# A change to a kernel

A Trainium2 kernel in Tile. Each change is traced through the code before it is run; then its result is given, and at the end why.

## The inputs

From the reference program:

~~~python
kernel_name = 'mk_flamingo_gated_d4_seqx_r4_a2a067'
~~~

The reference program's inputs, by name, type and shape:

~~~text
x: float32 [16, 128, 256]
ctx_1024: float32 [16, 128, 256]
fside_Bx1xSxS2_0: float32 [16, 1, 128, 128]
mask_BxSxS2_bk0: bool [16, 128, 128]
mask_BxS2_bk0: bool [16, 128]
g_xattn: float32 [4]
g_ffn: float32 [4]
L0_xattn_Wq: float32 [256, 256]
L0_xattn_bq: float32 [256]
L0_xattn_Wk: float32 [256, 256]
L0_xattn_bk: float32 [256]
L0_xattn_Wv: float32 [256, 256]
L0_xattn_bv: float32 [256]
L0_xattn_Wo: float32 [256, 256]
L0_xattn_bo: float32 [256]
L0_ffn_router_w: float32 [8, 256]
L0_ffn_gate_w: float32 [8, 704, 256]
L0_ffn_up_w: float32 [8, 704, 256]
L0_ffn_down_w: float32 [8, 256, 704]
L1_xattn_Wq: float32 [256, 256]
L1_xattn_bq: float32 [256]
L1_xattn_Wk: float32 [256, 256]
L1_xattn_bk: float32 [256]
L1_xattn_Wv: float32 [256, 256]
L1_xattn_bv: float32 [256]
L1_xattn_Wout: float32 [256, 256]
L1_xattn_bout: float32 [256]
L1_ffn_gate_w: float32 [8, 256]
L1_ffn_gate_bias: float32 [8]
L1_ffn_w1: float32 [8, 512, 256]
L1_ffn_w2: float32 [8, 256, 512]
L1_ffn_w3: float32 [8, 512, 256]
L1_ffn_sw1: float32 [512, 256]
L1_ffn_sw2: float32 [256, 512]
L1_ffn_sw3: float32 [512, 256]
L2_xattn_Wq: float32 [256, 256]
L2_xattn_bq: float32 [256]
L2_xattn_Wk: float32 [256, 256]
L2_xattn_bk: float32 [256]
L2_xattn_Wv: float32 [256, 256]
L2_xattn_bv: float32 [256]
L2_xattn_Wo: float32 [256, 256]
L2_xattn_bo: float32 [256]
L2_ffn_phi_w: float32 [2048, 256]
L2_ffn_phi_b: float32 [2048]
L2_ffn_expert_w: float32 [64, 256, 256]
L2_ffn_expert_b: float32 [64, 256]
L3_xattn_W_Q: float32 [256, 1024]
L3_xattn_W_K: float32 [256, 1024]
L3_xattn_W_V: float32 [256, 1024]
L3_xattn_W_O: float32 [1024, 256]
L3_ffn_Wq: float32 [256, 512]
L3_ffn_bq: float32 [512]
L3_ffn_bn_gamma: float32 [64]
L3_ffn_bn_beta: float32 [64]
L3_ffn_sub_key0: float32 [32, 32]
L3_ffn_sub_key1: float32 [32, 32]
L3_ffn_expert_down: float32 [256, 256]
L3_ffn_expert_up: float32 [256, 256]
~~~

## The kernel

This version passes the check below. Parts that the changes do not touch are left out, as marked.

~~~python
from contextlib import ExitStack
import numpy as np
import concourse.bacc as bacc
import concourse.bass as bass
import concourse.tile as tile
from concourse import mybir
from concourse._compat import with_exitstack
from concourse.bass_utils import run_bass_kernel_spmd
from concourse.masks import make_identity
F32 = mybir.dt.float32
I32 = mybir.dt.int32
BF16 = mybir.dt.bfloat16
# ... lines 13 to 15 left out
P = 128
B, S, D = 16, 128, 256
NH = 16
NG, GT = 4, 512
ENGINES = {mybir.EngineType.PE, mybir.EngineType.Activation, mybir.EngineType.DVE, mybir.EngineType.Pool}
# ... lines 21 to 23 left out
WSLOT = 4352
NBLK0 = B * S // P + 7
NBLK1 = 2 * B * S // P + 7
FEW0 = B * S // P + 4
FEW1 = 2 * B * S // P + 4
@with_exitstack
def flamingo_gated(ctx: ExitStack, tc: tile.TileContext, a, out):
    nc = tc.nc
    const = ctx.enter_context(tc.tile_pool(name="const", bufs=1))
    resid = ctx.enter_context(tc.tile_pool(name="resid", bufs=1))
    xtp = ctx.enter_context(tc.tile_pool(name="xtp", bufs=4))
    wp = ctx.enter_context(tc.tile_pool(name="wp", bufs=4))
    small = ctx.enter_context(tc.tile_pool(name="small", bufs=6))
    row = ctx.enter_context(tc.tile_pool(name="row", bufs=4))
    psum = ctx.enter_context(tc.tile_pool(name="psum", bufs=8, space=bass.MemoryType.PSUM))
    def bank(name):
        return psum.tile([P, 512], F32, tag="ps", name=name)
# ... lines 41 to 43 left out
    def load_x(b):
        nc.sync.dma_start(out=xb[b], in_=a["x"][b])
    gates = const.tile([P, 8], F32, name="gates")
    def load_gates():
        nc.sync.dma_start(out=gates[:, 0:4], in_=broadcast(a["g_xattn"], 4))
        nc.sync.dma_start(out=gates[:, 4:8], in_=broadcast(a["g_ffn"], 4))
        nc.scalar.activation(gates, gates, AF.Tanh)
    def gate_x(layer):
        return gates[:, layer : layer + 1]
    def gate_f(layer):
        return gates[:, 4 + layer : 5 + layer]
    ident = const.tile([P, P], F32, name="ident")
    make_identity(nc, ident)
    nhalf = const.tile([P, 1], F32, name="nhalf")
    nc.gpsimd.memset(nhalf, -0.5)
    ones = const.tile([P, P], F32, name="ones")
    nc.gpsimd.memset(ones, 1.0)
    before = const.tile([P, P], F32, name="before")
    nc.gpsimd.affine_select(
        out=before, in_=ones, compare_op=ALU.is_gt, fill=0.0, base=0, pattern=[[1, P]], channel_multiplier=-1
    )
    def counting(n, step, name):
        i = const.tile([P, n], I32, name=f"{name}i")
        nc.gpsimd.iota(i, pattern=[[step, n]], base=0, channel_multiplier=0)
        f = const.tile([P, n], F32, name=name)
        nc.vector.tensor_copy(f, i)
# ... lines 70 to 75 stand in the diff
    part = const.tile([P, 1], F32, name="part")
    nc.vector.tensor_copy(part, parti)
    pari = const.tile([P, 1], I32, name="pari")
# ... lines 79 to 81 left out
    nc.vector.tensor_scalar(parity[:, 0:1], parity[:, 1:2], -1.0, 1.0, ALU.mult, ALU.add)
    part1 = const.tile([P, 1], F32, name="part1")
    nc.vector.tensor_scalar(part1, part, 1.0, None, ALU.add)
# ... lines 85 to 88 left out
    normed = [tc.dram_tile([B * S, D], F32, name=f"normed{i}") for i in range(2)]
    spill = tc.dram_tile([B, P, 2048], F32, name="spill")
    results = [tc.dram_tile([(2 * B + n) * S, D], F32, name=f"results{i}") for i, n in enumerate((NBLK0, NBLK1))]
    def load_slot(src, cols, name, queue=nc.sync):
        t = wp.tile([P, WSLOT], F32, tag="w", name=name)
        queue.dma_start(out=t[:, 0:cols], in_=src)
        return t
    ctxp = ctx.enter_context(tc.tile_pool(name="ctxp", bufs=4))
    ctxT = {}
    def load_context(g):
        t = ctxp.tile([P, 2, GT], F32, tag="ctxT", name="ctxT")
        nc.sync.dma_start(out=t, in_=a["ctxT"][:, :, g * GT : (g + 1) * GT])
        ctxT[g] = t
    aw = {}
    def load_attention(layer, between=None):
# ... lines 104 to 114 stand in the diff
        for i in range(2):
# ... lines 116 to 125 stand in the diff
        nc.sync.dma_start(out=tgbo, in_=broadcast(a[f"bo{layer}"], D))
        if between is not None:
            between()
        for i, r, part in blocks:
            nc.sync.dma_start(
                out=wo[r], in_=part[:, 2560:3584].rearrange("p (c i m) -> p c i m", c=2, i=2)[:, :, i, :]
            )
        packed = {}
        for n, at in ((1, 3600), (0, 1024)):
# ... lines 135 to 141 left out
        nc.vector.tensor_scalar(bq, bqk[:, 0, :], 0.25, None, ALU.mult)
        nc.vector.tensor_scalar(tgbo, tgbo, gate_x(layer), None, ALU.mult)
        aw[layer] = dict(
            wq=packed[0], wk=packed[1], wv=t[:, 2048:2560].rearrange("p (c m) -> p c m", c=2), wo=wo,
# ... lines 146 to 156 stand in the diff
    def rsqrt(dst, src, eps):
        n = src.shape[-1]
        ve = small.tile([P, n], F32, tag=f"ve{n}", name="ve")
        nc.gpsimd.tensor_scalar(ve, src, eps, 1.0, ALU.add, ALU.mult)
        nc.gpsimd.tensor_tensor(dst, ve, nhalf.to_broadcast([P, n]), ALU.pow)
    def mean_rstd(src, eps=1e-5):
        st = small.tile([P, 6], F32, tag="st", name="st")
        nc.vector.bn_stats(out=st, in_=src)
# ... lines 165 to 169 left out
    def transposed(src, dst):
        pt = bank("pt")
        for c in range(2):
            nc.tensor.transpose(pt[:, c * P : (c + 1) * P], src[:, c * P : (c + 1) * P], ident)
        nc.scalar.copy(dst, pt[:, 0:256].rearrange("p (c t) -> p c t", c=2))
    class Norm:
        def __init__(self, into, keep=None, store=None):
            self.into, self.keep, self.store = into, keep, store
            self.known, self.rows, self.turned = {}, {}, {}
        def stats(self, b):
            self.known[b] = mean_rstd(xb[b])
        def apply(self, b):
            mv, rs = self.known.pop(b)
            xn = self.keep[b] if self.keep is not None else row.tile([P, D], F32, tag="xn", name="xn")
            nc.vector.tensor_scalar(xn, xb[b], mv[:, 0:1], rs, ALU.subtract, ALU.mult)
            if self.store is not None:
                nc.sync.dma_start(out=self.store[b * S : (b + 1) * S, :], in_=xn)
            self.rows[b] = xn
        def turn(self, b):
            transposed(self.rows.pop(b), self.into(b))
        def turn_to(self, b, ps):
            xn = self.rows.pop(b)
            for c in range(2):
                nc.tensor.transpose(ps[:, c * P : (c + 1) * P], xn[:, c * P : (c + 1) * P], ident)
            self.turned[b] = ps
        def take(self, b):
            nc.scalar.copy(self.into(b), self.turned.pop(b).rearrange("p (c t) -> p c t", c=2))
        def whole(self, b):
            self.stats(b)
            self.apply(b)
            self.turn(b)
    def in_groups(tiles, n, make):
        def into(b):
# ... lines 203 to 206 left out
    def add_gated(b, ps, gate):
        nc.vector.scalar_tensor_tensor(xb[b], ps, gate, xb[b], ALU.mult, ALU.add)
    def pipeline(n, *stages):
        for t in range(n + len(stages) - 1):
            for k, stage in enumerate(stages):
                if 0 <= t - k < n:
                    stage(t - k)
    def xattn64(layer, wqk, wvo, bias, after=()):
        G = 2
# ... lines 216 to 219 left out
        with ExitStack() as es:
            gp = es.enter_context(tc.tile_pool(name=f"qkv{layer}", bufs=2))
# ... lines 222 to 253 left out
            norm = Norm(in_groups(xnTs, G, lambda: gp.tile([P, 2, gt], F32, tag="xqT", name="xqT"))).whole
            def scores(b, half):
# ... lines 256 to 267 left out
                add, tiles = probs[b]
# ... lines 269 to 307 left out
            def output(b):
                oT = oTs.pop(b)
                po = bank("po")
                for k in range(8):
                    nc.tensor.matmul(po[:, 0:D], lhsT=oT[:, k, :], rhs=wo[:, k, :], start=(k == 0), stop=(k == 7))
                add_gated(b, po[:, 0:D], gate_x(layer))
            for t in range(B + 7 + len(after)):
                for half in range(2):
# ... lines 316 to 325 left out
                    if half == 0 and t < B:
                        norm(t)
# ... lines 328 to 330 left out
                    normalise(t - 4)
                if 0 <= t - 6 < B:
                    output(t - 6)
# ... lines 334 to 340 stand in the diff
        after, logits, take_logits, choose = after
        with ExitStack() as es:
            gp = es.enter_context(tc.tile_pool(name=f"qkv{layer}", bufs=2))
            ap = es.enter_context(tc.tile_pool(name=f"att{layer}", bufs=2))
            wq, wk, wo, bq, bk, tgbo = (w[k] for k in ("wq", "wk", "wo", "bq", "bk", "tgbo"))
            vbuf = []
            for n in range(3):
                v = gp.tile([P, 8, 48], F32, tag=f"v{n}", name="v", bufs=1)
                nc.gpsimd.memset(v[:, :, 16:32], 0.0)
                vbuf.append(v)
            kTs, qTs, xnTs, scored, probs, sums, heads, outs = {}, {}, {}, {}, {}, {}, {}, {}
            projected = {}
            raws = {}
            def keys(g):
                raws[g] = xtp.tile([P, 2, GT], F32, tag="xnT", name="kraw")
# ... lines 356 to 407 left out
            def fetch(b):
                src, picks, _ = joining
# ... lines 410 to 415 left out
            def join(b):
# ... lines 417 to 420 left out
            norm = Norm(in_groups(xnTs, G, lambda: gp.tile([P, 2, gt], F32, tag="xqT", name="xqT")))
# ... lines 422 to 451 left out
            def exps(b, js):
                tiles, mx = scored[b]
                if js[0] == 0:
                    sums[b] = small.tile([P, NH], F32, tag="sums", name="sums", bufs=3)
# ... lines 456 to 507 left out
            def add(b):
# ... lines 509 to 511 left out
            if bias is not None:
                bias_load, mask, make = bias
# ... lines 514 to 517 left out
            def turn_norm(b):
                turning[b] = bank("pt")
                norm.turn_to(b, turning[b][:, 0:256])
            def turn_after(b):
                ps = turning.pop(b + 7, None)
                if ps is None:
                    ps = bank("pt")
                after.turn_to(b, ps[:, 256:512])
            sign = 1.0 if bias is None else -1.0
            if joining is not None:
                for b in range(3):
                    fetch(b)
            else:
                join = None
            def part(stage, *args):
                return lambda b: stage(b, *args)
            if bias is None:
                stages = (
                    (4, part(exps, (0,))),
                    (3, value_rows),
                    (1, norm.take),
# ... lines 539 to 546 stand in the diff
                    (5, turn),
                    (5, part(take_turned, nc.vector.tensor_copy, (0, 2))),
                    (0, norm.apply),
                    (7, after.apply),
                    (0, output_bias),
                    (None, mask_keys),
                    (9, choose),
                    (8, logits),
                    (6, output),
                    (8, take_logits),
                    (4, normalise),
                    (6, add),
                    (5, part(take_turned, nc.scalar.copy, (1, 3))),
                    (None, part(project, True)),
                    (3, scores),
                    (3, part(maxima, range(4))),
# ... lines 563 to 568 stand in the diff
                    (1, bias_load),
                    (2, bias_mask),
                    (3, scores),
                    (4, part(exps, (0,))),
                    (1, norm.take),
                    (8, after.take),
# ... lines 575 to 582 stand in the diff
                    (None, project),
                    (0, norm.apply),
                    (7, after.apply),
                    (0, output_bias),
                    (None, mask_keys),
                    (3, part(maxima, (0, 1, 2))),
                    (5, turn),
                    (8, logits),
                    (6, output),
                    (4, normalise),
                    (3, part(maxima, (3,))),
                    (3, take_values),
                    (6, add),
                    (5, part(take_turned, nc.scalar.copy, range(4))),
                    (None, part(project, True)),
                    (8, take_logits),
# ... lines 599 to 610 stand in the diff
        xnT = {}
        return Norm(in_groups(xnT, 4, lambda: xtp.tile([P, 2, GT], F32, tag="xnT", name="xnT")), keep), xnT
    def pick_mask(pool, vals, best, k, mask):
# ... lines 614 to 618 left out
        nc.vector.tensor_scalar(mask, rep[:, 0:8], FOUND, None, ALU.is_equal)
    class Routing:
        def __init__(self, layer, pool, npicks, nblk, wr):
            self.layer, self.pool, self.nblk, self.wr = layer, pool, nblk, wr
            self.masks = [pool.tile([P, B, 8], F32, tag=f"mask{i}", name=f"mask{i}") for i in range(npicks)]
            self.all = self.masks[0]
            if npicks > 1:
                self.all = pool.tile([P, B, 8], F32, name="maskall")
            self.cum = pool.tile([P, B + 1, 8], F32, name="cum")
            nc.gpsimd.memset(self.cum[:, 0, :], 0.0)
        def logits(self, b, xT):
# ... lines 630 to 633 left out
        def choose(self, b, vals):
            best = self.pool.tile([P, 8], F32, tag="best", name="best", bufs=2)
            nc.vector.max(out=best, in_=vals)
            pick_mask(self.pool, vals, best, 1, self.masks[0][:, b, :])
# ... lines 638 to 648 stand in the diff
            nc.tensor.matmul(
                rank[:, 0 : B * 8], lhsT=before, rhs=self.all.rearrange("p b e -> p (b e)"), start=True, stop=False
            )
            nc.tensor.matmul(
# ... lines 653 to 658 stand in the diff
                t = pool.tile([P, 16], F32, tag=f"ends{i}", name=f"ends{i}")
                nc.gpsimd.memset(t[:, 0:8], 0.0)
                ends.append(t)
            nc.vector.tensor_tensor(
                over, pn[:, 0:8].unsqueeze(2).to_broadcast([P, 8, 16]),
                steps.unsqueeze(1).to_broadcast([P, 8, 16]), ALU.is_gt,
            )
            nc.vector.tensor_reduce(ends[0][:, 8:16], over, AX.X, ALU.add)
            for i in range(3):
                nc.vector.tensor_tensor(
                    ends[i + 1][:, 8:16], ends[i][:, 8:16], ends[i][:, 8 - (1 << i) : 16 - (1 << i)], ALU.add
                )
            end = ends[3]
            place = pool.tile([P, B, 8], F32, name="place")
            nc.vector.scalar_tensor_tensor(
                place, end[:, 7:15].unsqueeze(1).to_broadcast([P, B, 8]), float(P),
                rank[:, 0 : B * 8].rearrange("p (b e) -> p b e", e=8), ALU.mult, ALU.add,
            )
            n = len(self.masks)
            at = pool.tile([P, n, B], F32, name="at")
# ... lines 679 to 692 left out
            inblk = pool.tile([P, n * B, nblk], F32, name="inblk")
            nc.vector.tensor_tensor(
                inblk, blk.unsqueeze(2).to_broadcast([P, n * B, nblk]),
                count[:, 0:nblk].unsqueeze(1).to_broadcast([P, n * B, nblk]), ALU.is_equal,
            )
            high = pool.tile([P, n * B, nblk], BF16, name="high")
            nc.vector.tensor_tensor(
                high, inblk, tiles[:, 0 : n * B].unsqueeze(2).to_broadcast([P, n * B, nblk]), ALU.mult
            )
            low = pool.tile([P, n * B, nblk], BF16, name="low")
            nc.vector.tensor_scalar(low, inblk, part1, None, ALU.mult)
            found = bank("found")
            for i in range(n * B):
                hot = pool.tile([P, P], BF16, tag="hot", name="hot", bufs=4)
                nc.vector.tensor_scalar(hot, count, row[:, i : i + 1], None, ALU.is_equal)
                for k, t in enumerate((high, low)):
                    nc.tensor.matmul(
# ... lines 710 to 715 stand in the diff
            nc.vector.tensor_scalar(self.source, tok, B * S - 1, None, ALU.bitwise_and)
            idle = pool.tile([P, nblk], F32, name="idle")
            nc.vector.scalar_tensor_tensor(idle, found[:, 0:nblk], 0.0, spare[:, 0:nblk], ALU.is_equal, ALU.mult)
            self.target = self.pool.tile([P, nblk], I32, name="target")
            nc.vector.tensor_tensor(self.target, tok, idle, ALU.add)
            past = pool.tile([P, nblk, 8], F32, name="past")
            nc.vector.tensor_tensor(
                past, end[:, 8:16].unsqueeze(1).to_broadcast([P, nblk, 8]),
                count[:, 0:nblk].unsqueeze(2).to_broadcast([P, nblk, 8]), ALU.is_le,
# ... lines 725 to 736 stand in the diff
        table = src.rearrange("e p c -> (e p) c")
# ... lines 738 to 744 stand in the diff
                    in_offset=bass.IndirectOffsetOnAxis(ap=rows[:, j : j + 1], axis=0),
                )
            def load(j):
# ... lines 748 to 760 stand in the diff
                xT = mp.tile([P, 2, P], F32, tag="xT", name="xT")
                transposed(tokens[j], xT)
                tokens[j] = xT
            def gate_up(j, cut):
                i0, m = cut
                wgu = weights[j][:, 0 : 4 * inter].rearrange("p (g c i) -> p c g i", g=2, c=2)
                if i0 == 0:
                    hidden[j] = mp.tile([P, inter], F32, tag="h", name="h")
                pg = bank("pg")
                for k in range(2):
                    nc.tensor.matmul(
                        pg[:, 0 : 2 * m].rearrange("p (g i) -> p g i", g=2), lhsT=tokens[j][:, k, :],
                        rhs=wgu[:, k, :, i0 : i0 + m], start=(k == 0), stop=(k == 1),
                    )
                sg = mp.tile([P, 256], F32, tag="sg", name="sg", bufs=3)
                nc.scalar.activation(sg[:, 0:m], pg[:, 0:m], AF.Silu)
                nc.vector.tensor_tensor(hidden[j][:, i0 : i0 + m], sg[:, 0:m], pg[:, m : 2 * m], ALU.mult)
            def turn_hidden(j):
                h = hidden.pop(j)
                hT = mp.tile([P, nic, P], F32, tag="hT", name="hT")
                for c0 in range(0, nic, 4):
# ... lines 782 to 788 left out
                    full = min(n, inter // P - c0)
                    nc.scalar.copy(hT[:, c0 : c0 + full, :], pt[:, 0 : full * P].rearrange("p (c t) -> p c t", c=full))
                    if full < n:
                        nc.vector.tensor_copy(hT[0:m, c0 + full, :], pt[0:m, full * P : n * P])
                hiddenT[j] = hT
            def down(j):
                wd = weights.pop(j)[:, 4 * inter : width].rearrange("p (c d) -> p c d", c=nic)
                hT = hiddenT.pop(j)
                pd = bank("pd")
                for ic in range(nic):
                    m = min(P, inter - ic * P)
                    nc.tensor.matmul(
                        pd[:, 0:D], lhsT=hT[0:m, ic, :], rhs=wd[0:m, ic, :], start=(ic == 0), stop=(ic == nic - 1)
                    )
                y = mp.tile([P, D], F32, tag="y", name="y", bufs=3)
                nc.vector.tensor_copy(y, pd[:, 0:D])
                i = nc.gpsimd.indirect_dma_start(
                    out=results[layer], in_=y, in_offset=None,
                    out_offset=bass.IndirectOffsetOnAxis(ap=routing.target[:, j : j + 1], axis=0),
# ... lines 808 to 816 stand in the diff
                    if first <= t - 1 < last:
# ... lines 818 to 878 stand in the diff
            nc.sync.dma_start(out=wr, in_=a["rw0"])
            routing = Routing(0, rp, 1, NBLK0, wr)
            vals = [rp.tile([P, 16], F32, tag=f"lg{i}", name=f"lg{i}") for i in range(2)]
# ... lines 882 to 884 left out
            def into(b):
                turned[b] = rp.tile([P, 2, P], F32, tag="rT", name="rT", bufs=2)
                return turned[b]
            products = {}
            def logits(b):
# ... lines 890 to 900 stand in the diff
            wr = rp.tile([P, 2, 8], F32, name="wr1")
            nc.sync.dma_start(out=wr, in_=a["rw1"])
            gb = rp.tile([P, 8], F32, name="gb1")
            nc.sync.dma_start(out=gb, in_=broadcast(a["gb1"], 8))
            routing = Routing(1, rp, 2, NBLK1, wr)
            weights = [const.tile([P, B], F32, tag=f"wt{i}", name=f"wt{i}") for i in range(2)]
            xnT = {}
            into = in_groups(xnT, 4, lambda: xtp.tile([P, 2, GT], F32, tag="xnT", name="xnT"))
# ... lines 909 to 911 left out
            for i in range(2):
                t = rp.tile([P, 4, 8], F32, tag=f"top{i}", name=f"top{i}")
                nc.gpsimd.memset(t, SENT)
                tops.append(t)
# ... lines 916 to 918 left out
            def logits(b):
                products[b] = routing.logits(b, xnT[b // 4][:, :, b % 4 * S : (b % 4 + 1) * S])
            def take_logits(b):
                pr = products.pop(b)
                red = small.tile([P, 1], F32, tag="red1", name="red")
                nc.vector.tensor_reduce(red, pr, AX.X, ALU.max, negate=True)
# ... lines 925 to 932 stand in the diff
                    nc.vector.tensor_tensor(vals[:, :, 0:8], lg[:, g, :], gb.unsqueeze(1).to_broadcast([P, 4, 8]), ALU.add)
                    best = rp.tile([P, 4, 8], F32, tag="best4", name="best4")
                    for i in range(4):
                        nc.vector.max(out=best[:, i, :], in_=vals[:, i, :])
                    for k, t in enumerate(tops):
                        nc.vector.tensor_copy(t[:, :, 0 : k + 1], best[:, :, 0 : k + 1])
                elif b >= 4 and part == 1:
                    g = slice(g.start - 4, g.start)
                    for t, mask in zip(tops, (routing.masks[0], routing.all)):
                        rep = rp.tile([P, 4, 16], F32, tag="rep4", name="rep4", bufs=2)
                        for i in range(4):
                            nc.vector.match_replace(
                                out=rep[:, i, :], in_to_replace=t[:, i, :], in_values=vals[:, i, :], imm_value=FOUND
                            )
                        nc.vector.tensor_scalar(mask[:, g, :], rep[:, :, 0:8], FOUND, None, ALU.is_equal)
                elif b >= 4 and part == 2:
                    g = slice(g.start - 4, g.start)
                    first, both = routing.masks[0][:, g, :], routing.all[:, g, :]
                    nc.vector.tensor_tensor(routing.masks[1][:, g, :], both, first, ALU.subtract)
                    for i in range(g.start, g.stop):
                        routing.count(i)
                    for t, m in zip(weights, routing.masks):
                        own = rp.tile([P, 4, 8], F32, tag="own4", name="own4")
                        nc.vector.tensor_tensor(own, lg[:, g, :], m[:, g, :], ALU.mult)
                        nc.vector.tensor_reduce(t[:, g], own, AX.X, ALU.add)
# ... lines 958 to 969 stand in the diff
            kept = es.enter_context(ExitStack())
            kp = kept.enter_context(tc.tile_pool(name="keep", bufs=1))
            keep = [kp.tile([P, D], F32, tag=f"k{b}", name=f"k{b}") for b in range(B)]
            norm, xnT = norm_stage(keep)
            attention2((norm, None, None, None), joining)
            yp = es.enter_context(tc.tile_pool(name="soft", bufs=1))
            pb = yp.tile([P, 2048], F32, name="phib")
            nc.sync.dma_start(out=pb, in_=broadcast(a["phib"], 2048))
            phi = load_slot(a["phi"], 4096, "phi")[:, 0:4096].rearrange("p (c n) -> p c n", c=2)
            yt = [yp.tile([P, 2, D], F32, tag=f"yt{c}", name=f"yt{c}") for c in range(8)]
            for c in range(8):
                for i in range(2):
                    e0 = 8 * c + 4 * i
                    nc.sync.dma_start(
                        out=yt[c][:, i, :], in_=a["eb2"][e0 : e0 + 4].unsqueeze(1).to_broadcast([4, 32, D])
# ... lines 985 to 987 left out
            def load_experts(n):
                ews[n] = load_slot(a["ew2"][n], 4096, f"ew{n}")[:, 0:4096].rearrange("p (e c d) -> p e c d", e=8, c=2)
# ... lines 990 to 1046 left out
                    t = xtp.tile([P, 2, GT], F32, tag="xnT", name="cwe").rearrange("p c t -> p (c t)")
# ... lines 1048 to 1065 left out
            def combine_exp(b, q):
                part = logits_of(b, q * 512, 512)
# ... lines 1068 to 1168 left out
            with tc.tile_pool(name="comb", bufs=3) as cp:
# ... lines 1170 to 1210 left out
    def attention_ffn3():
        norm, xnT = norm_stage()
        attention3(after=[norm.whole])
        with ExitStack() as es:
            kp = es.enter_context(tc.tile_pool(name="pk", bufs=1))
            pp = es.enter_context(tc.tile_pool(name="pw", bufs=2))
            wt = load_slot(a["w3"], 2048, "w3", nc.gpsimd)
            wq = wt[:, 0:1024].rearrange("p (c m) -> p c m", c=2)
            wd = wt[:, 1024:1536].rearrange("p (c m) -> p c m", c=2)
# ... lines 1220 to 1255 left out
            stats = kp.tile([P, 4, NG, 6], F32, name="stats")
# ... lines 1257 to 1328 left out
            def products(b):
                qn = squares.pop(b)[:, 1]
                ps = bank("ps")
# ... lines 1332 to 1355 left out
            def weigh(b):
# ... lines 1357 to 1368 left out
                rest = pp.tile([P, 1], F32, tag="rest", name="rest", bufs=3)
# ... lines 1370 to 1378 left out
            def mix(b):
                pr, rest = picked.pop(b)
                we = bank("we")
# ... lines 1382 to 1388 left out
            def weight(b):
                ew = pp.tile([P, D], F32, tag="ew", name="ew")
                nc.vector.tensor_tensor(ew, eh[b], summed.pop(b)[:, 0:D], ALU.mult)
                mixed[b] = ew
            def turn(b):
                turned[b] = pp.tile([P, 2, P], F32, tag="eT", name="eT")
                transposed(mixed.pop(b), turned[b])
            def project(b):
                eT = turned.pop(b)
                outs[b] = bank("po")
                for k in range(2):
                    nc.tensor.matmul(outs[b][:, 0:D], lhsT=eT[:, k, :], rhs=wu[:, k, :], start=(k == 0), stop=(k == 1))
            def leave(b):
                add_gated(b, outs.pop(b)[:, 0:D], gate_f(3))
# ... lines 1403 to 1406 left out
            )
            with tc.manual_schedule(engines=ENGINES):
                for t in range(B + 7):
# ... lines 1410 to 1416 stand in the diff
            def load(b):
                m = rp.tile([P, S], a["mask"].dtype, tag="m", name="m")
                nc.sync.dma_start(out=m, in_=a["mask"][b])
                r = rp.tile([P, S], F32, tag="r", name="r")
                nc.sync.dma_start(out=r, in_=a["rel"][b])
                loaded[b] = m, r
            def mask(b):
                mf = rp.tile([P, S], F32, tag="mf", name="mf")
                nc.gpsimd.tensor_scalar(mf, loaded[b][0], -1.0, HUGE, ALU.add, ALU.mult)
                return mf
            def make(b, mf):
                r = loaded.pop(b)[1]
                f = rp.tile([P, 1], F32, tag="f", name="f")
                nc.vector.tensor_reduce(f, mf, AX.X, ALU.max)
# ... lines 1431 to 1437 stand in the diff
        with tc.tile_pool(name="kpm", bufs=1) as rp:
            m = rp.tile([P, B, S], a["mask_k"].dtype, name="mk")
            nc.sync.dma_start(out=m, in_=a["mask_k"].unsqueeze(0).to_broadcast([P, B, S]))
            def bias(b):
                mf = rp.tile([P, S], F32, tag="mf", name="mf", bufs=2)
                nc.vector.tensor_scalar(mf, m[:, b, :], -HUGE, None, ALU.mult)
                return mf
            xattn64(3, wa, wb, bias, after)
    def attention0(after):
        xattn16(0, after=after)
    def attention2(after, joining):
        load_attention(2)
        xattn16(2, after=after, joining=joining)
    attention_ffn2(attention_ffn1(attention_ffn0()))
    attention_ffn3()
def _rows(w, c):
    n = w.shape[-1]
    return w.reshape(*w.shape[:-2], c, P, n).swapaxes(-3, -2).reshape(*w.shape[:-2], P, c * n)
def _head_slots(w):
    o = np.zeros((*w.shape[:-1], NH, 32), w.dtype)
    o[..., 0:16] = w.reshape(*w.shape[:-1], NH, 16)
# ... lines 1459 to 1467 left out
def _experts(gate, up, down):
    inter = gate.shape[1]
    nic = -(-inter // P)
# ... lines 1471 to 1473 left out
def layout(i):
# ... lines 1475 to 1477 left out
    shared = [np.concatenate([i[f"L1_ffn_{w}"], i[f"L1_ffn_s{w}"][None]]) for w in ("w1", "w3", "w2")]
    arrays = dict(
# ... lines 1480 to 1484 left out
        mask=i["mask_BxSxS2_bk0"],
# ... lines 1486 to 1490 left out
        we0=_experts(i["L0_ffn_gate_w"], i["L0_ffn_up_w"], i["L0_ffn_down_w"]),
# ... lines 1492 to 1496 left out
        we1=_experts(*shared),
# ... lines 1498 to 1531 left out
~~~

## The check

Each version is built for the chip and then run in the instruction-level simulator with its race detector on. The run must end, and the outputs must be finite and agree with the reference within bounds. A version can fail by a data race, a semaphore race, a deadlock, NaN or inf, wrong values, a read of memory that it has not written, or a refusal by the build. The simulator fills memory that was never written with NaN and refuses most reads of bytes that still belong to an earlier tile. Tile gives a tile its slot at its first write; tiles of one tag take their slots in the order in which the code first writes them, while other ready work may be reordered; a deadlock over slots is found when the kernel is built.

## Change 1, to the kernel above

~~~diff
--- before.py
+++ after.py
@@ -70,6 +70,7 @@
         return f
     count = counting(P, 1, "count")
     steps = counting(16, P, "steps")
+    nc.vector.memset(steps[:, 0:1], -1.0)
     tiles = counting(2 * B, P, "tiles")
     parti = const.tile([P, 1], I32, name="parti")
     nc.gpsimd.iota(parti, pattern=[[0, 1]], base=0, channel_multiplier=1)
@@ -104,11 +105,6 @@
         t = wp.tile([P, WSLOT], F32, tag="w", name=f"aw{layer}")
         src = a[f"aw{layer}"]
         nc.sync.dma_start(out=t[:, 1024:2048], in_=src[:, 1024:2048])
-        if between is not None:
-            load_context(0)
-            for b in range(2):
-                load_x(b)
-            load_gates()
         bqk = t[:, 3328:3332].rearrange("p (n c) -> p n c", n=2)
         wo = t[:, 2560:3072].rearrange("p (c m) -> p c m", c=2)
         blocks = []
@@ -116,10 +112,20 @@
             for j in range(4):
                 blocks.append((i, slice(64 * i + 16 * j, 64 * i + 16 * (j + 1)), src[32 * j : 32 * j + 16, :]))
         for i, r, part in blocks:
-            nc.sync.dma_start(
+            (nc.sync if between is None else nc.scalar).dma_start(
                 out=bqk[r], in_=part[:, 3584:3592].rearrange("p (n c i) -> p n c i", n=2, c=2)[:, :, :, i]
             )
+        if between is not None:
+            load_context(0)
+            for b in range(2):
+                load_x(b)
+            load_context(1)
+            load_gates()
         nc.sync.dma_start(out=t[:, 0:1024], in_=src[:, 0:1024])
+        if between is not None:
+            for b in range(2, 4):
+                load_x(b)
+            load_context(2)
         nc.sync.dma_start(out=t[:, 2048:2560], in_=src[:, 2048:2560])
         nc.sync.dma_start(out=t[:, 3340:3596], in_=broadcast(a[f"bv{layer}"], D))
         tgbo = t[:, 3072:3328]
@@ -146,11 +152,10 @@
             bq=bq, bk=bqk[:, 1, :], bv=t[:, 3340:3596], tgbo=tgbo,
         )
     def load_others():
-        for b in range(2, 10):
+        for b in range(4, 10):
             load_x(b)
-            if b % 2:
-                if b // 2 < NG:
-                    load_context(b // 2)
+            if b == 5:
+                load_context(3)
     load_attention(0, load_others)
     for b in range(10, B):
         load_x(b)
@@ -334,7 +339,7 @@
                 for k, stage in enumerate(after):
                     if 0 <= t - 7 - k < B:
                         stage(t - 7 - k)
-    def xattn16(layer, bias=None, after=None, joining=None):
+    def xattn16(layer, bias=None, after=None, joining=None, draining=None):
         w = aw[layer]
         G = 2
         gt = G * S
@@ -539,8 +544,8 @@
                     (8, after.take),
                     (6, take_heads),
                     (4, part(exps, (1, 2, 3))),
-                    (0, join),
-                    (0, norm.stats),
+                    (-1, join),
+                    (-1, norm.stats),
                     (7, after.stats),
                     (None, project),
                     (3, take_values),
@@ -563,6 +568,7 @@
                     (0, turn_norm),
                     (7, turn_after),
                     (5, values),
+                    (None, draining),
                 )
             else:
                 stages = (
@@ -575,8 +581,8 @@
                     (6, take_heads),
                     (4, part(exps, (1, 2, 3))),
                     (7, after.stats),
-                    (0, join),
-                    (0, norm.stats),
+                    (-1, join),
+                    (-1, norm.stats),
                     (9, choose),
                     (2, bias_make),
                     (3, value_rows),
@@ -599,12 +605,14 @@
                     (0, turn_norm),
                     (7, turn_after),
                     (5, values),
+                    (None, draining),
                 )
             with tc.manual_schedule(engines=ENGINES):
                 for t in range(-1, B + 11):
                     for lag, stage in stages:
                         if lag is None:
-                            stage(t)
+                            if stage is not None:
+                                stage(t)
                         elif stage is not None and 0 <= t - lag < B + (2 if stage == choose and layer == 1 else 0):
                             stage(t - lag)
     def norm_stage(keep=None):
@@ -638,11 +646,14 @@
             self.count(b)
         def count(self, b):
             nc.vector.tensor_tensor(self.cum[:, b + 1, :], self.cum[:, b, :], self.all[:, b, :], ALU.add)
-        def solve(self):
+        def solve(self, fillers=None):
             nblk, cum = self.nblk, self.cum
             with tc.tile_pool(name=f"solve{self.layer}", bufs=1) as pool:
-                self.fill(pool, nblk, cum)
-        def fill(self, pool, nblk, cum):
+                with tc.manual_schedule(engines=ENGINES):
+                    nc.scalar.activation(pool.tile([P, 1], F32, name="warm"), nhalf, AF.Silu)
+                    self.fill(pool, nblk, cum, fillers or [lambda: None] * 4)
+        def fill(self, pool, nblk, cum, fillers):
+            fillers[0]()
             pn = bank("pn")
             nc.tensor.matmul(pn[:, 0:8], lhsT=ones, rhs=cum[:, B, :], start=True, stop=True)
             rank = bank("rank")
@@ -653,6 +664,7 @@
                 rank[:, 0 : B * 8], lhsT=ones, rhs=cum[:, 0:B, :].rearrange("p b e -> p (b e)"),
                 start=False, stop=True,
             )
+            fillers[1]()
             over = pool.tile([P, 8, 16], F32, name="over")
             ends = []
             for i in range(4):
@@ -710,6 +722,7 @@
                         found[:, 0:nblk], lhsT=hot, rhs=t[:, i, :],
                         start=(i == 0 and k == 0), stop=(i == n * B - 1 and k == 1),
                     )
+            fillers[2]()
             tok = pool.tile([P, nblk], I32, name="tok")
             nc.vector.tensor_scalar(tok, found[:, 0:nblk], -1.0, None, ALU.add)
             self.source = self.pool.tile([P, nblk], I32, name="source")
@@ -725,12 +738,13 @@
             )
             expert = pool.tile([P, nblk], F32, name="expert")
             nc.vector.tensor_reduce(expert, past, AX.X, ALU.add)
-            nc.vector.tensor_scalar(expert, expert, 7.0, float(P), ALU.min, ALU.mult)
+            nc.gpsimd.tensor_scalar(expert, expert, 7.0, float(P), ALU.min, ALU.mult)
             self.rows = self.pool.tile([P, nblk], I32, name="rows")
-            nc.vector.tensor_scalar(self.rows, expert, part, None, ALU.add)
+            nc.gpsimd.tensor_scalar(self.rows, expert, part, 1.0, ALU.add, ALU.mult)
             self.used = self.pool.tile([P, 1], I32, name="used")
-            nc.vector.tensor_copy(self.used, end[:, 15:16])
-    def sorted_experts(routing, src, inter, few, lead=None):
+            nc.gpsimd.tensor_copy(self.used, end[:, 15:16])
+            fillers[3]()
+    def sorted_experts(routing, src, inter, few, first, lead=None, last=None):
         layer, nblk = routing.layer, routing.nblk
         nic = (inter + P - 1) // P
         width = 4 * inter + nic * D
@@ -738,7 +752,7 @@
         cuts = [(i0, min(256, inter - i0)) for i0 in range(0, inter, 256)]
         with ExitStack() as es:
             mp = es.enter_context(tc.tile_pool(name=f"moe{layer}", bufs=2))
-            weights, again, tokens, hidden, hiddenT = {}, {}, {}, {}, {}
+            weights, tokens, hidden, hiddenT = {}, {}, {}, {}
             def fetch(out, of, rows, j):
                 nc.gpsimd.indirect_dma_start(
                     out=out, out_offset=None, in_=of,
@@ -748,13 +762,11 @@
                 load_weights(j)
                 load_tokens(j)
             def load_weights(j):
-                w = again.get(j)
-                if w is None:
-                    w = wp.tile([P, WSLOT], F32, tag="w", name=f"we{layer}")
+                w = wp.tile([P, WSLOT], F32, tag="w", name=f"we{layer}")
                 fetch(w[:, 0:width], table, routing.rows, j)
                 weights[j] = w
             def load_tokens(j):
-                xr = mp.tile([P, D], F32, tag="xr", name="xr", bufs=5)
+                xr = routing.pool.tile([P, D], F32, tag="xr", name="xr", bufs=5)
                 fetch(xr, normed[layer], routing.source, j)
                 tokens[j] = xr
             def turn_tokens(j):
@@ -808,9 +820,9 @@
                 )
                 tc.declare_no_dep(i.ins, group=f"results{layer}", reason="each row of results is written once")
                 tc.add_to_no_dep_group(f"results{layer}", i.ins)
-            def blocks(first, last, ahead):
+            def blocks(first, last):
                 for t in range(first - 1, last + 1):
-                    if ahead == 3 and first + 3 <= t + 3 < last:
+                    if first + 3 <= t + 3 < last:
                         load(t + 3)
                     if first <= t < last:
                         gate_up(t, cuts[0])
@@ -818,61 +830,76 @@
                         turn_hidden(t - 1)
                     if first <= t + 1 < last:
                         turn_tokens(t + 1)
+                    if t < first and behind is not None:
+                        behind()
                     if first <= t < last:
                         for cut in cuts[1:]:
                             gate_up(t, cut)
                     if first <= t - 1 < last:
                         down(t - 1)
-                    if ahead < 3 and first + 2 <= t + 1 < last:
-                        load_weights(t + 1)
-            for j in range(2):
-                load(j)
+            weights[0] = first
+            with tc.manual_schedule(engines=ENGINES):
+                load_tokens(0)
+                load_weights(1)
+                load_tokens(1)
+                load(2)
             if lead is not None:
                 lead()
             used = nc.values_load(
                 routing.used[0:1, 0:1], min_val=1, max_val=nblk,
                 skip_runtime_bounds_check_because="it only steers the branch",
             )
+            behind = None
             with tc.If(used > few):
                 for j in range(few, nblk):
-                    load_tokens(j)
-                for j in range(few, few + 2):
-                    load_weights(j)
-                for j in range(few, nblk - 2):
-                    again[j + 2] = weights[few + (j - few) % 2]
-                blocks(few, nblk, 2)
-            load(2)
-            blocks(0, few, 3)
-    def shared_expert(t, inter, xnT, gate):
-        nic = inter // P
-        wgu = t[:, 0 : 4 * inter].rearrange("p (g c i) -> p g c i", g=2, c=2)
-        wd = t[:, 4 * inter : 4 * inter + nic * D].rearrange("p (c d) -> p c d", c=nic)
-        with tc.tile_pool(name="shared", bufs=2) as mp:
-            hTs = {}
-            def gate_up(g):
-                hTs[g] = mp.tile([P, nic, GT], F32, tag="hT", name="hT")
-                for ic in range(nic):
-                    ps = [bank("pg"), bank("pu")]
-                    for i in range(2):
-                        for k in range(2):
-                            nc.tensor.matmul(
-                                ps[i], lhsT=wgu[:, i, k, ic * P : (ic + 1) * P], rhs=xnT[g][:, k, :],
-                                start=(k == 0), stop=(k == 1),
-                            )
-                    sg = mp.tile([P, GT], F32, tag="sg", name="sg", bufs=3)
-                    nc.scalar.activation(sg, ps[0], AF.Silu)
-                    nc.vector.tensor_tensor(hTs[g][:, ic, :], sg, ps[1], ALU.mult)
-            def down(g):
-                hT = hTs.pop(g)
-                for i in range(4):
-                    pd = bank("pd")
-                    for ic in range(nic):
-                        nc.tensor.matmul(
-                            pd[:, 0:D], lhsT=hT[:, ic, i * S : (i + 1) * S], rhs=wd[:, ic, :],
-                            start=(ic == 0), stop=(ic == nic - 1),
-                        )
-                    add_gated(4 * g + i, pd[:, 0:D], gate)
-            pipeline(NG, gate_up, down)
+                    load(j)
+                    blocks(j, j + 1)
+            behind = last
+            blocks(0, few)
+    class Shared:
+        def __init__(self, t, inter, xnT, gate):
+            self.pool, self.xnT, self.gate = None, xnT, gate
+            self.nic = inter // P
+            self.wgu = t[:, 0 : 4 * inter].rearrange("p (g c i) -> p g c i", g=2, c=2)
+            self.wd = t[:, 4 * inter : 4 * inter + self.nic * D].rearrange("p (c d) -> p c d", c=self.nic)
+            self.hTs, self.sums, self.gated = {}, {}, {}
+        def product(self, g, ic, i):
+            ps = self.sums[g, ic, i] = bank("pgu")
+            for k in range(2):
+                nc.tensor.matmul(
+                    ps, lhsT=self.wgu[:, i, k, ic * P : (ic + 1) * P], rhs=self.xnT[g][:, k, :],
+                    start=(k == 0), stop=(k == 1),
+                )
+        def bend(self, g, ic):
+            sg = self.gated[g, ic] = self.pool.tile([P, GT], F32, tag="sg", name="sg", bufs=3)
+            nc.scalar.activation(sg, self.sums.pop((g, ic, 0)), AF.Silu)
+        def hide(self, g, ic):
+            if ic == 0:
+                self.hTs[g] = self.pool.tile([P, self.nic, GT], F32, tag="hT", name="hT")
+            nc.vector.tensor_tensor(
+                self.hTs[g][:, ic, :], self.gated.pop((g, ic)), self.sums.pop((g, ic, 1)), ALU.mult
+            )
+        def gate_up(self, g, first=0):
+            for ic in range(first, self.nic):
+                for i in range(2):
+                    self.product(g, ic, i)
+                self.bend(g, ic)
+                self.hide(g, ic)
+        def down(self, g):
+            hT = self.hTs.pop(g)
+            for i in range(4):
+                pd = bank("pd")
+                for ic in range(self.nic):
+                    nc.tensor.matmul(
+                        pd[:, 0:D], lhsT=hT[:, ic, i * S : (i + 1) * S], rhs=self.wd[:, ic, :],
+                        start=(ic == 0), stop=(ic == self.nic - 1),
+                    )
+                add_gated(4 * g + i, pd[:, 0:D], self.gate)
+        def rest(self, done):
+            self.gate_up(0, done)
+            for g in range(1, NG):
+                self.gate_up(g)
+                self.down(g - 1)
     def attention_ffn0():
         with tc.tile_pool(name="r0", bufs=1) as rp:
             wr = rp.tile([P, 2, 8], F32, name="wr0")
@@ -890,11 +917,14 @@
                 products[b] = routing.logits(b, turned.pop(b))
             def take_logits(b):
                 nc.vector.tensor_copy(vals[b % 2][:, 0:8], products.pop(b))
+            first = []
             def choose(b):
+                if b == 4:
+                    first.append(load_slot(a["we0"][0], a["we0"].shape[2], "we0"))
                 routing.choose(b, vals[b % 2])
             attention0((Norm(into, store=normed[0]), logits, take_logits, choose))
             routing.solve()
-            sorted_experts(routing, a["we0"], 704, FEW0)
+            sorted_experts(routing, a["we0"], 704, FEW0, first[0])
         return results[0], 1, lambda i, b: gate_f(0)
     def attention_ffn1(joining):
         with tc.tile_pool(name="r1", bufs=1) as rp:
@@ -925,8 +955,11 @@
                 nc.scalar.activation(lg[:, b, :], pr, AF.Exp, bias=red, accum_out=tot[:, b : b + 1])
             def wide(t):
                 return t.unsqueeze(2).to_broadcast([P, 4, 8])
+            ready = []
             def choose(b):
                 part, g = (b + 1) % 4, slice(b // 4 * 4, b // 4 * 4 + 4)
+                if b in (4, 6):
+                    ready.append(load_slot(a["we1"][8 if b == 4 else 0], 3072, "ws"))
                 if part == 0:
                     nc.vector.reciprocal(tot[:, g], tot[:, g])
                     nc.vector.tensor_tensor(lg[:, g, :], lg[:, g, :], wide(tot[:, g]), ALU.mult)
@@ -958,12 +991,35 @@
                     if g.stop == B:
                         for t in weights:
                             nc.vector.tensor_scalar(t, t, gate_f(1), None, ALU.mult)
-            attention1((Norm(into, store=normed[1]), logits, take_logits, choose), joining)
-            ws = load_slot(a["we1"][8], 3072, "ws")
-            routing.solve()
-            def shared():
-                shared_expert(ws, 512, xnT, gate_f(1))
-            sorted_experts(routing, a["we1"][0:8], 512, FEW1, shared)
+            with ExitStack() as es:
+                shared = []
+                def draining(t):
+                    if B + 5 <= t < B + 7:
+                        shared[0].product(0, 0, t - B - 5)
+                def open_shared(b):
+                    if b == 8:
+                        shared.append(Shared(ready[0], 512, xnT, gate_f(1)))
+                    choose(b)
+                attention1((Norm(into, store=normed[1]), logits, take_logits, open_shared), joining, draining)
+                sh = shared[0]
+                sh.pool = es.enter_context(tc.tile_pool(name="shared", bufs=2))
+                def gap0():
+                    for i in range(2):
+                        sh.product(0, 1, i)
+                    for ic in range(2):
+                        sh.bend(0, ic)
+                def gap1():
+                    sh.hide(0, 0)
+                    for i in range(2):
+                        sh.product(0, 2, i)
+                    sh.bend(0, 2)
+                def gap3():
+                    for ic in (1, 2):
+                        sh.hide(0, ic)
+                routing.solve((gap0, gap1, lambda: None, gap3))
+                sorted_experts(
+                    routing, a["we1"][0:8], 512, FEW1, ready[1], lambda: sh.rest(3), lambda: sh.down(NG - 1)
+                )
         return results[1], 2, lambda i, b: weights[i][:, b : b + 1]
     def attention_ffn2(joining):
         with ExitStack() as es:
@@ -1410,7 +1466,7 @@
                     for lag, stage in stages:
                         if 0 <= t - lag < B:
                             stage(t - lag)
-    def attention1(after, joining):
+    def attention1(after, joining, draining):
         load_attention(1)
         with tc.tile_pool(name="rel", bufs=3) as rp:
             loaded = {}
@@ -1431,7 +1487,7 @@
                 nc.vector.tensor_scalar(f, f, -1.0, None, ALU.is_ge)
                 nc.vector.scalar_tensor_tensor(r, r, 0.25, mf, ALU.mult, ALU.add)
                 return r, f
-            xattn16(1, (load, mask, make), after, joining)
+            xattn16(1, (load, mask, make), after, joining, draining)
     def attention3(after):
         wa = load_slot(a["wqk3"], 4096, "wqk3", nc.gpsimd)
         wb = load_slot(a["wvo3"], 4096, "wvo3", nc.gpsimd)
~~~

### Trace

1. Hunks in order.
 - `steps[:, 0:1]` is set to -1.0 by VectorE.
 - `load_attention`: the eight `bqk` loads move to the scalar queue for layer 0, and the x, context and gate loads are reordered; `load_others` shrinks.
 - `xattn16`: new parameter `draining`; `join` and `norm.stats` go from lag 0 to -1; a `(None, draining)` stage is added, with a None test in the loop.
 - `solve`/`fill`: a manual schedule, a `warm` tile, four fillers, and three ops moved to GpSimd (`expert`, `rows`, `used`).
 - `sorted_experts`: `first` and `last` arguments, no `again`, `xr` in `routing.pool`, `blocks` without `ahead`, a `behind` hook, loads 0 to 2 before the `If`, and an `If` body that loads and runs one block at a time.
 - `shared_expert` becomes class `Shared` (tags `sg`, `hT`, banks `pgu` and `pd`).
 - `attention_ffn0` and `attention_ffn1`: early `load_slot` of expert 0 and of the shared weights (tag `w`), and `Shared` split over `draining`, gaps, lead and last.

2. `steps`. `counting` writes 0, 128, ... with `tensor_copy`, then the memset overwrites column 0. Both writes are tracked by Tile on one tile. `over` is `pn > steps`, so every expert now has at least one block. The worst sum in layer 0: seven experts of 0 or 1 tokens give 7 blocks, and the eighth needs at most 16, total 23 = `NBLK0`. Layer 1: 32 + 7 = 39 = `NBLK1`. `expert` counts ends at or below the block number; the first end is at least 1, so block 0 is always expert 0. That justifies `weights[0] = first`, with `a["we0"][0]` and `a["we1"][0]`. Width for layer 0: 4·704 + 6·256 = 4352 = `WSLOT`. Closed.

3. Load order. Context 0, 1, 2 are loaded inside `load_attention` and 3 at `b == 5`; x 0 to 3 are loaded there and 4 to 9 in `load_others`. Each is loaded once, and `ctxp` has 4 slots for 4 contexts. `gates` is loaded before `tgbo` is scaled by `gate_x`. A scalar-queue DMA is HWDGE like the sync one, and no cast is involved. Closed.

4. Lag -1. At t = -1, `0 <= t - lag` gives stage(0): `join(0)`, `stats(0)`. At t = 0 `stats(1)` precedes `apply(0)`; `known` then holds two of the norm's entries. The visible `small` tags in `rsqrt` and `mean_rstd` have 6 slots. The last is `stats(15)` at t = 14. The body of `join` is left out; its order against its own fetches does not change. Nothing printed breaks.

5. GpSimd ops. `expert`, `past`, `end`, `part`, `rows` and `used` are all SBUF tiles, so the Trainium skill's ban on GpSimd with PSUM is not touched. `tensor_scalar` there takes the two-op form already used by `rsqrt`, with `part` as a [P, 1] scalar. Values stay below 2^24. Closed.

6. PSUM in layer 1. At t = 21 and 22, `product(0, 0, 0)` and `product(0, 0, 1)` take two of 8 banks and keep them into `solve`. `shared[0]` exists since `open_shared(8)` at t = 17, and `ready[0]` since b = 4 at t = 13. `xnT[0]` was filled by `after.take(3)` at t = 11. In `gap0`, two more banks are taken and `bend` releases two `i = 0` banks. After `pn` and `rank` four are in use; `gap1` frees `(0, 0, 1)`, takes two and frees one, so five are held, then `found` and the left-out `row` work. `gap3` frees the remaining two. `hTs[0]` is written for ic 0, 1, 2 by the gaps, and ic 3 by `rest(3)`, which calls `gate_up(0, 3)`. All four rows are written before `down(0)`. No fault found.

7. `xr` in `routing.pool`, bufs 5: tokens 0, 1, 2 live, one more in the `If`; `turn_tokens` replaces the entry, so the slot comes back. Closed.

8. Weight slots, layer 0. `wp` has `bufs=4`, all under `tag="w"`. After `aw0` dies, held before the `If`: `first`, block 1, block 2, that is three. In the `If` each trip `load(j)` takes the fourth; `blocks(j, j + 1)` reads it at `down(j)` and frees it. j = 20, 21, 22 reuse it. Closes with nothing to spare.

9. Weight slots, layer 1. Is there also a fourth slot here?
 - `ready[0]` is `load_slot(a["we1"][8], ...)`: the shared weights, slot 1.
 - `ready[1]` is `load_slot(a["we1"][0], ...)`: slot 2.
 - `load_weights(1)` and `load(2)`: slots 3 and 4, once `aw1` is dead.
 - `lead` is `sh.rest(3)`: it runs `gate_up` for all groups but `down(g - 1)` only for g = 1, 2, 3, so `down` for 0, 1, 2.
 - The `If` follows, with `behind = None`. For j = 36 = `FEW1`, `load(j)` does `wp.tile(... tag="w")` and `fetch` writes it: a fifth tile.

 Which of the four can be free by then? Blocks 0, 1, 2 are read only in `blocks(0, few)` after the `If`. The shared tile is read by `self.wd` in `sh.down(NG - 1)`, which is `last`; it is called only as `behind()` at t = -1 of `blocks(0, few)`, also after the `If`. So all four have readers after the `If`, and the fifth write waits for one of them.

10. Could the scheduler lift `down(3)` in front of the `If`? This part is not under `manual_schedule`. Yet `down(3)` writes `pd = bank("pd")` of tag `ps`, and the `If` body writes `ps` tiles first in code order: `pt` in `transposed`, `pg` in `gate_up`, `pd` in `down`. Tiles of one tag are first written in code order, so `pd` of `down(3)` comes after the `If`'s banks. Those in `gate_up(36)` need the weights of block 36, which need the slot held for `down(3)`. The `If` is also one scheduling unit, so its body cannot be interleaved with outside work. The cycle is shut: block 36's weights → release of `ws` → `down(3)` → the `If`.

 Does it depend on the data, since the branch may not be taken? No: slots are assigned when the kernel is built, and the body is there whichever way the branch goes. The removed code does not show this count: it held two blocks before the `If`, took two within it, had finished all reads of `ws` in `lead`, and issued `load(2)` only afterwards, four in all.

11. Remaining places. `behind` is a closure variable set before both calls of `blocks`; the inner `first, last` parameters shadow the outer ones only within `blocks`, and `behind = last` is outside it. `draining=None` for layers 0 and 2 is caught by the new None test. The SBUF total cannot be formed from the printed lines; `shared` was already open beside `moe1` before.

12. Weighing. The arithmetic of minimum one block, the early loads and the PSUM holds all stand. The weight-slot count in layer 1 does not: five live `w` tiles against `bufs=4`, with every release behind the `If`. It occurs on every schedule that keeps tag order, and is met at build time, before any value is computed. The forecast is a slot deadlock found by the build.

Verdict before the run: it deadlocks (chance of passing: 7 in 100).

### Result

The version deadlocked.

~~~text
DeadlockException: Deadlock detected!
Tile we0_2787 (needed by I-2786, BassTileConditionalBlock from kernel.py::853) is waiting for a slot of tag 'w' of pool 'wp' (bufs=4); only 3 of that tag's slots are held (by we0_1603, we0_2762, we0_2770), but this control-flow block can't start until as many are free as its body uses.
If the tiles on a line above must be live at the same time, raise bufs= for their tag or give some of them another tag.
  line 1584, in kernel: with tile.TileContext(nc) as tc:
~~~

## Trying a fix

The message refuses the `If` of layer 0: `we0_2787` finds tag `w` (`bufs=4`) with three slots held, by `we0_1603` (`first`), `we0_2762` and `we0_2770` (blocks 1 and 2). Its body calls `load(j)` for j = 20, 21, 22, three separate tiles. All must be free at the start, and only one is. Step 8 counted them one after another. Dropping `again` and moving `load(2)` forward set this off. The tag `xr` would need 3 + 3 against `bufs=5`. Layer 1 also holds `ws` for `last`, so four `w` slots are full there, as step 9 found. A repair needs one weight tile for the whole body, refilled per block, and `load(2)` behind the `If`. That keeps `last`, `first` and the single-block loop.

~~~diff
--- before.py
+++ after.py
@@ -762,6 +762,7 @@
                 load_weights(j)
                 load_tokens(j)
-            def load_weights(j):
-                w = wp.tile([P, WSLOT], F32, tag="w", name=f"we{layer}")
+            def load_weights(j, w=None):
+                if w is None:
+                    w = wp.tile([P, WSLOT], F32, tag="w", name=f"we{layer}")
                 fetch(w[:, 0:width], table, routing.rows, j)
                 weights[j] = w
@@ -843,5 +844,4 @@
                 load_weights(1)
                 load_tokens(1)
-                load(2)
             if lead is not None:
                 lead()
@@ -852,7 +852,11 @@
             behind = None
             with tc.If(used > few):
+                w = None
                 for j in range(few, nblk):
-                    load(j)
+                    load_weights(j, w)
+                    w = weights[j]
+                    load_tokens(j)
                     blocks(j, j + 1)
+            load(2)
             behind = last
             blocks(0, few)
~~~

At the `If`, tag `w` now holds two tiles in layer 0 and three in layer 1, plus one for the body: at most four. `xr` needs 2 + 3 = 5. Refilling the body's tile is ordered by Tile after `down(j)`. After the `If`, `load(3)` can take the slot that `down(NG - 1)` frees. Still open are the SBUF total and faults in later parts that the build had not reached, so passing is likely but not certain. Chance of passing: 81 in 100.

The patched version passed the check.

The run confirms that the patched version builds and runs correctly in the simulator, not on a chip. It cures the slot fault, but gives up the third block's prefetch before the `If`, in layer 0 too. "A repair needs" is too strong: with the one refilled weight tile, layer 0 could keep `load(2)` early if `xr` had six slots. Neither the `xr` count nor the layer 1 count was tested alone.

## Why change 1 failed

The deciding rule comes from the message: a control-flow block starts only when as many slots of a tag are free as its body uses. It reports one free slot of tag `w` as too few, so the body counts for more than one, although each of its three tiles is read to the end before the next is made. That they count as exactly three is inferred, and the passing run agrees with that.

The lines removed by the change kept within this rule. Two weight tiles were written before the `If` in layer 0 and three in layer 1, where `lead` had finished with the shared weights. The body then made two more and refilled the first of them through `again`, and `load(2)` came afterwards.

On a chip. The build stops while the instructions are being ordered, so no program exists and nothing reaches a chip.

The trace in hindsight. The outcome was forecast, but from the wrong place: the build stopped in layer 0, which step 8 cleared. False there is "Closes with nothing to spare": one free slot does not serve three separate tiles in the body. Step 7 makes the same slip for `xr` with "one more in the `If`"; three held and three in the body make six against 5. Step 6 miscounts without harm: after `gap1` four banks are held, and five is only the peak inside it. Step 12 is false in placing the fault in "layer 1" alone.

Steps 9 and 10 hold as a count: five `w` tiles against four slots in layer 1. No run tested it alone, since layer 0 stopped the build first and the patched version removes both excesses. Step 10's "one scheduling unit" was the right idea, not applied to step 8. Steps 4 and 6 left unseen bodies open; the failing result settles neither, and the passing run shows no fault in them under the check.

To carry over. When tiles are allocated inside an `If`, add, for each tag with slots held across it by later readers, every slot its body takes to those held, check the sum against `bufs`, and do not assume for such a tag that trips inside the block reuse one free slot.
